# A change to a kernel

A Trainium2 kernel in raw Bass. Each change is traced through the code before it is run; then its result is given, and at the end why.

## The inputs

From the reference program:

~~~python
kernel_name = 'mk_gnn_resnorm_d2_gnn_r8_0d7f06'
~~~

The reference program's inputs, by name, type and shape:

~~~text
x: float32 [12500, 128]
src: int32 [212500]
dst: int32 [212500]
edge_attr_128: float32 [212500, 128]
L0_gnn_WQ: float32 [128, 128]
L0_gnn_WK: float32 [128, 128]
L0_gnn_WV: float32 [128, 128]
L0_gnn_WE: float32 [128, 128]
L0_gnn_bn_gamma: float32 [128]
L0_gnn_bn_beta: float32 [128]
L1_gnn_W: float32 [128, 128]
L1_gnn_att_src: float32 [128]
L1_gnn_att_dst: float32 [128]
L1_gnn_bias_gat: float32 [128]
L1_gnn_W1: float32 [128, 128]
L1_gnn_b1: float32 [128]
L1_gnn_g1: float32 [128]
L1_gnn_be1: float32 [128]
L1_gnn_W2: float32 [128, 128]
L1_gnn_b2: float32 [128]
L1_gnn_g2: float32 [128]
L1_gnn_be2: float32 [128]
~~~

## The kernel

This version passes the check below. Parts that the changes do not touch are left out, as marked.

~~~python
from contextlib import ExitStack
import concourse.bass as bass
from concourse import mybir
F32 = mybir.dt.float32
I32 = mybir.dt.int32
ALU = mybir.AluOpType
ACT = mybir.ActivationFunctionType
AX = mybir.AxisListType.X
P = 128
D = 128
H = 8
DH = D // H
N = 12500
E = 212500
G = 512
NG = -(-N // G)
NP = NG * G
T = G // P
CE = 512
K = CE // P
U, V = 8, 16
B = 8
STAGES = 3
NC = -(-(-(-E // CE)) // V) * V
CR = 104
CJ = NC // CR
W = 64
SG = N // NG
# ... lines 29 to 31 left out
SHIFTS = N // W + 1
# ... lines 33 to 43 left out
assert V % U == 0 and U == B and NG * SG == N and (NG - 5) % 4 == 0 and CR * CJ == NC and LAST <= P and NG % 2 == 1
WQ, WK, WV, WE, W1G, WM1, WM2 = range(7)
(GAMMA0, BETA0, ASRC, ADST, BGAT, B1, G1, BE1, B2, G2, BE2) = range(11)
class Steps:
    def __init__(self, eng, sem, start=0):
        self.eng, self.sem, self.start, self.n = eng, sem, start, 0
    def ordered(self, ins):
        self.n += 1
        ins.then_inc(self.sem, 1)
        self.eng.wait_ge(self.sem, self.start + self.n)
def alone(eng, passed):
    eng.sem_inc(passed, 1)
def lead(eng, sems, by):
    for sem in sems:
        eng.sem_inc(sem, by)
def counted(nc, ctx, m, name):
    m["used"].append(ctx.enter_context(nc.semaphore(name)))
    return m["used"][-1]
def over_groups(eng, body):
    with eng.Fori(0, NG // 2) as turn:
        body(turn * 2, 0)
        body(turn * 2 + 1, 1)
    body(NG - 1, 0)
def over_groups_ahead(eng, body, slots=2):
    with eng.Fori(0, (NG - 5) // slots) as turn:
        for s in range(slots):
            body(turn * slots + s, s)
    for g in range(NG - 5, NG):
        body(g, g % slots)
def exists(g):
    return not isinstance(g, int) or g < NG
def over_chunks(eng, body, last, slots):
    turns = last // slots - 1
    with eng.Fori(0, turns) as turn:
        for u in range(slots):
            body(turn * slots + u, u, False)
    for c in range(turns * slots, last):
        body(c, c % slots, True)
def over_far_windows(eng, m, body):
    most = eng.value_load(m["base_row"][FAR_ROW:FAR_ROW + 1, NC:NC + 1], min_val=0, max_val=N - 1)
    with eng.If(most >= W):
        with eng.register() as visit:
            eng.reg_mov(visit, 0)
            def windows(c):
                reach = eng.value_load(m["base_row"][FAR_ROW:FAR_ROW + 1, bass.ds(c, 1)], min_val=0, max_val=N - 1)
                with eng.If(reach >= W):
                    with eng.Fori(1, reach // W + 1) as j:
                        eng.reg_add(visit, visit, 1)
                        body(c, j, eng.snap(visit, min_val=1, max_val=NC * SHIFTS))
            with eng.Fori(0, NC - 1) as c:
                windows(c)
            windows(NC - 1)
def window_base(nc, eng, m, c, j):
# ... lines 97 to 102 stand in the diff
    entry = ap[bass.ds(i, 1)]
    return entry.rearrange("a p k d -> p (a k) d") if len(ap.shape) == 4 else entry.rearrange("a p k -> p (a k)")
def before(i, slot, each, slots):
    return (i - slot) * (each // slots)
def landed(i, slot, each, slots):
    return before(i, slot, each, slots) + each
def build(nc, xt, xk, src_cols, dst_rows, dst_cols, edges, weights, vectors, out):
    with ExitStack() as ctx:
        def sb(name, shape, dt=F32):
            return ctx.enter_context(nc.sbuf_tensor(name, shape, dt))
        def dram(name, shape, dt=F32):
            return nc.dram_tensor(name, shape, dt, kind="Internal").ap()
        m = {}
        m["q_table"] = dram("q_table", [NP, D])
        m["kv_table"] = dram("kv_table", [NP, 2 * D])
        m["xl_table"] = dram("xl_table", [NP, ROW1])
        m["ad_row"] = dram("ad_row", [NP])
        m["x1t_table"] = dram("x1t_table", [P, NP])
        m["den_rows"] = dram("den_rows", [H, NP])
        m["inv_rows"] = dram("inv_rows", [H, NP])
        m["den_row1"] = dram("den_row1", [NP])
        m["inv_row1"] = dram("inv_row1", [NP])
        m["base_table"] = dram("base_table", [NC], I32)
        m["far_table"] = dram("far_table", [NC], I32)
        m["acc"] = sb("acc", [P, 2, NP])
        m["dst_local"] = sb("dst_local", [P, NC, K])
        m["base_row"] = sb("base_row", [P, NC + 1], I32)
        m["w"] = sb("w", [P, 7, D])
        m["vec"] = sb("vec", [P, 11])
        m["ident"] = sb("ident", [P, P])
        m["iota"] = sb("iota", [P, W])
        m["shifts"] = sb("shifts", [P, SHIFTS])
        m["used"] = []
        m["passed"] = ctx.enter_context(nc.semaphore("passed"))
        m["rows_in"] = [ctx.enter_context(nc.semaphore(f"rows_in{i}")) for i in range(V)]
        m["power"] = sb("power", [P, T])
        edges0(nc, m, xk, src_cols, dst_rows, dst_cols, edges, weights, vectors)
        far_windows0(nc, m, src_cols, edges)
        m["third"] = sb("third", [P, NP])
        nodes0(nc, m, xt)
        edges1(nc, m, src_cols)
        far_windows1(nc, m, src_cols)
        nodes1(nc, m, out)
def edges0(nc, m, xk, src_cols, dst_rows, dst_cols, edges, weights, vectors):
    with ExitStack() as ctx:
        sem = lambda name: counted(nc, ctx, m, name)
        sb = lambda name, shape, dt=F32: ctx.enter_context(nc.sbuf_tensor(name, shape, dt))
        ps = lambda name, shape: ctx.enter_context(nc.psum_tensor(name, shape, F32))
        acc = m["acc"]
# ... lines 152 to 158 left out
        rows = acc[0:CR, 0, 0:CJ * CE].rearrange("p (j e) -> p j e", e=CE)
        low = acc[0:CR, 0, CJ * CE:2 * CJ * CE].rearrange("p (j e) -> p j e", e=CE)
        rows_i = acc[0:CR, 0, 2 * CJ * CE:3 * CJ * CE].bitcast(I32).rearrange("p (j e) -> p j e", e=CE)
        cols_i = acc[:, 0, 3 * CJ * CE:3 * CJ * CE + NC * K].bitcast(I32).rearrange("p (c k) -> p c k", k=K)
        nodes_x = acc[:, 1, :].rearrange("p (g k q) -> p g k q", k=T, q=P)
# ... lines 164 to 177 left out
        kv_in = m["rows_in"][0:U]
        hot_ready, turned, copied = sem("hot_ready"), sem("hot_turned"), sem("hot_copied")
        spread, gated, scored = sem("spread"), sem("gated"), sem("scored")
        weighed, valued, summed, added = sem("weighed"), sem("valued"), sem("summed"), sem("added")
        mult, clear = sem("mult"), sem("cleared")
        idx = sb("idx", [P, 2, B * K], I32)
        eat = sb("eat", [P, 4, CE])
        qw = sb("qw", [W, 4, D])
        kv = sb("kv_g", [P, U, K, 2 * D])
# ... lines 187 to 197 left out
        block = ctx.enter_context(nc.Block())
        @block.sync
        def _(sp):
            sp.dma_start(rows_i, dst_rows.rearrange("(p j) e -> p j e", j=CJ)).then_inc(rows_in, 16)
            sp.dma_start(cols_i, dst_cols).then_inc(cols_in, 16)
            def load_src(first, i):
                sp.dma_start(idx[:, i], src_cols[:, bass.ds(first, B * K)]).then_inc(src_in[i], 16)
            def load_edges(c, u):
                sp.dma_start(eat[:, u % 4], edges[bass.ds(c, 1)].rearrange("a d e -> d (a e)")).then_inc(edge_in[u % 4], 16)
            def load_window(c, u):
                base = sp.value_load(m["base_row"][0:1, bass.ds(c, 1)], min_val=0, max_val=N - 1)
                sp.dma_start(qw[:, u % 4], m["q_table"][bass.ds(base, W), :]).then_inc(window_in[u % 4], 16)
            load_src(0, 0)
            load_src(B * K, 1)
# ... lines 212 to 220 left out
            sp.dma_start(m["base_row"][0:1, 0:NC], m["base_table"].unsqueeze(0)).then_inc(base_back, 16)
            sp.dma_start(m["base_row"][FAR_ROW:FAR_ROW + 1, 0:NC], m["far_table"].unsqueeze(0)).then_inc(base_back, 16)
            sp.dma_start(base_all_i[:], m["base_table"].partition_broadcast(P)).then_inc(base_back, 16)
# ... lines 224 to 233 left out
            for u in range(4):
                load_window(u, u)
            def body(c, v, peeled):
                sp.wait_ge(spread, c + 1 + LEAD)
                if not (peeled and c + 4 >= NC):
                    load_edges(c + 4, v)
                    load_window(c + 4, v)
                if v % B == 5 and not (peeled and c + 11 >= NC):
                    sp.wait_ge(kv_in[7], landed(c, v % U, 16 * K, U))
                    load_src((c - v) * K + (v // B + 2) * (B * K), v // B)
            over_chunks(sp, body, NC, V)
        @block.gpsimd
        def _(pool):
            nc.gpsimd.memset(m["ident"][:], 0.0).then_inc(ident_zero, 1)
            pool.wait_ge(ident_zero, 1)
            nc.gpsimd.affine_select(out=m["ident"][:], in_=m["ident"][:], compare_op=ALU.not_equal, fill=1.0,
                                    base=0, pattern=[[-1, P]], channel_multiplier=1).then_inc(made, 1)
            nc.gpsimd.iota(m["iota"][:], pattern=[[1, W]], base=0, channel_multiplier=0,
                           allow_small_or_imprecise_dtypes=True).then_inc(made, 1)
            nc.gpsimd.iota(m["shifts"][:], pattern=[[W, SHIFTS]], base=0, channel_multiplier=0,
# ... lines 254 to 256 left out
            nc.gpsimd.memset(acc[:, 0], 0.0).then_inc(clear, 1)
            def gather(c, v, last=False):
                u, i = v % U, v // B
                if u == 0:
                    pool.wait_ge(src_in[i], landed(c, v, 16, V))
                alone(pool, m["passed"])
                for k in range(-(-LAST // P) if last else K):
                    nc.gpsimd.indirect_dma_start(
                        out=kv[:, u, k], out_offset=None, in_=m["kv_table"],
                        in_offset=bass.IndirectOffsetOnAxis(ap=idx[:, i, u * K + k:u * K + k + 1],
# ... lines 267 to 269 left out
            for u in range(U):
                gather(u, u)
            def body(c, v, peeled):
                pool.wait_ge(summed, c + 1 + LEAD)
                gather(c + U, (v + U) % V, peeled and c + U == NC - 1)
            over_chunks(pool, body, NC - U, V)
# ... lines 276 to 278 left out
        def _(pe):
            lead(pe, [spread, summed], LEAD)
            wkv = m["w"][:, WK:WV + 1, :].rearrange("p a d -> p (a d)")
            pe.wait_ge(weights_in, 32)
            for g in range(NG):
                for piece, (first, end) in enumerate(XK_PIECES):
                    if g == first:
# ... lines 286 to 306 left out
            def spread_out(c, u, first=False):
                b = u % 2
                pe.wait_ge(edge_in[u % 4], landed(c, u % 4, 16, 4))
                if not first:
# ... lines 311 to 313 left out
                pe.wait_ge(window_in[u % 4], landed(c, u % 4, 16, 4))
# ... lines 315 to 317 left out
                mm.then_inc(spread, 1)
# ... lines 319 to 330 left out
            def body(c, u, peeled):
                if not (peeled and c + 2 >= NC):
                    turn(c + 2, (u + 2) % U)
                if not (peeled and c + 1 >= NC):
                    spread_out(c + 1, (u + 1) % U)
                sum_up(c, u)
            over_chunks(pe, body, NC, U)
        @block.scalar
        def _(act):
            act.dma_start(m["w"][:], weights).then_inc(weights_in, 16)
            for piece, (first, end) in enumerate(XK_PIECES):
                act.dma_start(acc[:, 1, first * G:end * G], xk[:, first * G:end * G]).then_inc(xk_in[piece], 16)
# ... lines 343 to 357 left out
            def copy_out(c, u, first=False):
                b = u % 2
                act.wait_ge(turned, c + 1)
                if not first:
                    act.wait_ge(spread, c - 1 + LEAD)
                nc.scalar.copy(hott[:, b], ps_hott[0:W, b]).then_inc(copied, 1)
            def weigh(c, u, first=False):
                b = u % 2
                act.wait_ge(scored, c + 1)
                if not first:
                    act.wait_ge(summed, c - 1 + LEAD)
                nc.scalar.activation(pex[:, b].rearrange("p k (h d) -> p (k h) d", d=DH),
                                     score[:, b].unsqueeze(2).to_broadcast([P, K * H, DH]), ACT.Exp).then_inc(weighed, 1)
            copy_out(0, 0, True)
            copy_out(1, 1, True)
            weigh(0, 0, True)
            def body(c, u, peeled):
                if not (peeled and c + 2 >= NC):
                    copy_out(c + 2, (u + 2) % U)
                if not (peeled and c + 1 >= NC):
                    weigh(c + 1, (u + 1) % U)
            over_chunks(act, body, NC, U)
        @block.vector
        def _(dve):
# ... lines 382 to 389 left out
            do(nc.vector.tensor_tensor(far_f[0:CR, :], far_f[0:CR, :], base_f[0:CR, :], ALU.subtract))
# ... lines 391 to 396 left out
            do(nc.vector.tensor_tensor(m["dst_local"][:], m["dst_local"][:],
                                       base_all[:].unsqueeze(2).to_broadcast([P, NC, K]), ALU.subtract))
            reach = far_row[FAR_ROW:FAR_ROW + 1]
            do(nc.vector.tensor_copy(reach[:, 0:NC], m["base_row"][FAR_ROW:FAR_ROW + 1, 0:NC]))
            do(nc.vector.tensor_reduce(reach[:, NC:NC + 1], reach[:, 0:NC], AX, ALU.max))
            do(nc.vector.tensor_copy(m["base_row"][FAR_ROW:FAR_ROW + 1, NC:NC + 1], reach[:, NC:NC + 1]))
# ... lines 403 to 405 left out
            def one_hot(c, u):
                nc.vector.tensor_tensor(hot[:, u % 4],
                                        m["dst_local"][:, bass.ds(c, 1), :].rearrange("p a k -> p (a k)")
# ... lines 409 to 411 left out
            def attend(c, u):
                b = u % 2
                short = 16 * (K - -(-LAST // P)) if isinstance(c, int) and c == NC - 1 else 0
                flat = lambda v: v.rearrange("p k d -> p (k d)")
                dve.wait_ge(spread, c + 1 + LEAD)
                dve.wait_ge(kv_in[u], landed(c, u, 16 * K, U) - short)
# ... lines 418 to 431 left out
            def add_up(c, u):
                b = u % 2
                base = dve.value_load(m["base_row"][0:1, bass.ds(c, 1)], min_val=0, max_val=N - 1)
                window = acc[:, 0:2, bass.ds(base, W)]
                dve.wait_ge(summed, c + 1 + LEAD)
                dve.wait_ge(added, c + LEAD)
                nc.vector.tensor_tensor(window, window, ps_sum[:, b, 0:2 * W].rearrange("p (a w) -> p a w", w=W),
# ... lines 439 to 443 left out
            nc.vector.memset(acc[:, 1], ATTN_EPS).then_inc(clear, 1)
# ... lines 445 to 447 left out
            def body(c, u, peeled):
                if not (peeled and c + 3 >= NC):
                    one_hot(c + 3, (u + 3) % U)
                if not (peeled and c + 1 >= NC):
                    attend(c + 1, (u + 1) % U)
                add_up(c, u)
                if not (peeled and c + 1 >= NC):
                    value(c + 1, (u + 1) % U)
            over_chunks(dve, body, NC, U)
def far_windows0(nc, m, src_cols, edges):
    with ExitStack() as ctx:
        sem = lambda name: counted(nc, ctx, m, name)
        sb = lambda name, shape, dt=F32: ctx.enter_context(nc.sbuf_tensor(name, shape, dt))
        ps = lambda name, shape: ctx.enter_context(nc.psum_tensor(name, shape, F32))
        src_in, edge_in, kv_in = sem("far0_src_in"), sem("far0_edge_in"), sem("far0_kv_in")
        hot_ready, turned, copied = sem("far0_hot_ready"), sem("far0_turned"), sem("far0_copied")
        spread, scored, weighed = sem("far0_spread"), sem("far0_scored"), sem("far0_weighed")
# ... lines 465 to 475 left out
        block = ctx.enter_context(nc.Block())
        @block.sync
        def _(sp):
            def body(c, j, visit):
                sp.dma_start(idx[:], src_cols[:, at(c, K)]).then_inc(src_in, 16)
                base = window_base(nc, sp, m, c, j)
                sp.dma_start(qw[:], m["q_table"][bass.ds(base, W), :]).then_inc(edge_in, 16)
                sp.dma_start(eat[:], edges[bass.ds(c, 1)].rearrange("a d e -> d (a e)")).then_inc(edge_in, 16)
# ... lines 484 to 486 left out
        def _(pool):
            def body(c, j, visit):
                pool.wait_ge(src_in, visit * 16)
                alone(pool, m["passed"])
                for k in range(K):
                    nc.gpsimd.indirect_dma_start(
                        out=kv[:, k], out_offset=None, in_=m["kv_table"],
                        in_offset=bass.IndirectOffsetOnAxis(ap=idx[:, k:k + 1], axis=0)).then_inc(kv_in, 16)
            over_far_windows(pool, m, body)
        @block.tensor
        def _(pe):
            def body(c, j, visit):
# ... lines 499 to 510 left out
                mm.then_inc(spread, 1)
# ... lines 512 to 520 left out
        def _(act):
            def body(c, j, visit):
                act.wait_ge(turned, visit)
                nc.scalar.copy(hott[:], ps_hott[0:W, :]).then_inc(copied, 1)
                act.wait_ge(scored, visit)
                nc.scalar.activation(pex[:].rearrange("p k (h d) -> p (k h) d", d=DH),
                                     score[:].unsqueeze(2).to_broadcast([P, K * H, DH]), ACT.Exp).then_inc(weighed, 1)
            over_far_windows(act, m, body)
        @block.vector
        def _(dve):
            dve.sem_inc(step, 4)
            def body(c, j, visit):
                do = Steps(dve, step, visit * 4).ordered
                do(nc.vector.tensor_tensor(nodes[:], m["iota"][:], m["shifts"][:, bass.ds(j, 1)].to_broadcast([P, W]),
                                           ALU.add))
                nc.vector.tensor_tensor(hot[:], m["dst_local"][:, bass.ds(c, 1), :].rearrange("p a k -> p (a k)")
# ... lines 537 to 539 left out
                dve.wait_ge(spread, visit)
# ... lines 541 to 548 left out
                base = window_base(nc, dve, m, c, j)
                window = m["acc"][:, 0:2, bass.ds(base, W)]
                dve.wait_ge(summed, visit)
                nc.vector.tensor_tensor(window, window, ps_sum[:, 0:2 * W].rearrange("p (a w) -> p a w", w=W),
# ... lines 553 to 555 left out
def batch_norm_scale(nc, do, mv, rstd, scale, shift, gamma, beta):
    do(nc.vector.tensor_tensor(scale, rstd, gamma, ALU.mult))
    do(nc.vector.tensor_tensor(shift, mv[:, 0:1], scale, ALU.mult))
    return nc.vector.tensor_tensor(shift, beta, shift, ALU.subtract)
# ... lines 560 to 570 left out
def nodes0(nc, m, xt):
    with ExitStack() as ctx:
        sem = lambda name: counted(nc, ctx, m, name)
        sb = lambda name, shape, dt=F32: ctx.enter_context(nc.sbuf_tensor(name, shape, dt))
        ps = lambda name, shape: ctx.enter_context(nc.psum_tensor(name, shape, F32))
# ... lines 576 to 589 left out
        acc, third, vec, w = m["acc"], m["third"], m["vec"], m["w"]
        xt_in = [sem(f"xt_in{piece}") for piece in range(len(PIECES))]
        stats = sb("bn_slices", [P, NG, 6])
        mv, scale, shift = sb("bn_mv", [P, 2]), sb("bn_scale", [P, 1]), sb("bn_shift", [P, 1])
# ... lines 594 to 614 left out
        block = ctx.enter_context(nc.Block())
        den = sb("den0", [P, H * NP // P])
        def inverse_back(eng, heads):
            for piece, (first, end) in enumerate(PIECES):
                for h in heads:
                    eng.dma_start(acc[h * DH:(h + 1) * DH, 1, first * G:end * G],
                                  m["inv_rows"][h, first * G:end * G].partition_broadcast(DH)).then_inc(inv_in[piece], 16)
        @block.sync
        def _(sp):
            sp.dma_start(m["den_rows"], acc[0:P:DH, 1, :]).then_inc(den_out, 16)
            for piece, (first, end) in enumerate(PIECES):
                sp.dma_start(third[:, first * G:end * G], xt[:, first * G:end * G]).then_inc(xt_in[piece], 16)
# ... lines 627 to 633 left out
            def body(g, s):
# ... lines 635 to 638 left out
                sp.dma_start(m["ad_row"][at(g, G)].unsqueeze(0), ad[:, s]).then_inc(row_out[s], 16)
# ... lines 640 to 644 left out
        def _(pool):
            for piece, (first, end) in enumerate(PIECES):
                pool.wait_ge(xt_in[piece], 16)
                with pool.Fori(first, end) as g:
                    pool.wait_ge(divided, g + 1)
                    nc.gpsimd.tensor_tensor(acc[:, 0, at(g, G)], acc[:, 0, at(g, G)], third[:, at(g, G)],
# ... lines 651 to 654 left out
            nc.gpsimd.memset(acc[:, 1], 1.0).then_inc(ones_set, 1)
# ... lines 656 to 660 left out
        def _(pe):
# ... lines 662 to 666 left out
            def turn_y(g, s):
                pe.wait_ge(y_ready, g + 1 + LEAD)
                if not (isinstance(g, int) and g < 2):
# ... lines 670 to 698 left out
        def _(act):
# ... lines 700 to 703 left out
            nc.scalar.copy(w1gt[:], ps_x1t[:, 0:D]).then_inc(wt_copied, 1)
            act.wait_ge(scale_ready, 1)
            def batch_norm(g, s):
                if not (isinstance(g, int) and g < 2):
                    act.wait_ge(y_ready, g - 1 + LEAD)
                nc.scalar.activation(hn[:, s], acc[:, 0, at(g, G)], ACT.Identity, bias=shift[:], scale=scale[:]).then_inc(hn_ready, 1)
# ... lines 710 to 716 left out
            def keep_x1t(g, s):
                act.wait_ge(x1_turned, g + 1 + LEAD)
                act.wait_ge(x1t_out[s], before(g, s, 16, 2) + DMA_LEAD)
                nc.scalar.copy(x1t[:, s], ps_x1t[:]).then_inc(x1t_ready, 1)
            def rows_out(g, s):
                act.wait_ge(rows_made, g + 1)
                act.wait_ge(row_out[s], before(g, s, 32, 2) + DMA_LEAD)
                nc.scalar.copy(xl[:, s], ps_xl[:, :, 0:ROW1])
                nc.scalar.copy(ad[:, s], ps_ad[0:1, :]).then_inc(row_ready, 1)
# ... lines 726 to 737 left out
        def _(dve):
# ... lines 739 to 741 left out
            def divide(g):
                part = acc[:, 0, at(g, G)]
                nc.vector.tensor_tensor(part, part, acc[:, 1, at(g, G)], ALU.mult).then_inc(divided, 1)
            def slice_stats(g):
                dve.wait_ge(h_ready, g + 1)
                nc.vector.bn_stats(stats[:, bass.ds(g, 1)].rearrange("p a s -> p (a s)"),
                                   acc[:, 0, at(g, SG)]).then_inc(counted_slices, 1)
            for piece, (first, end) in enumerate(PIECES):
                dve.wait_ge(inv_in[piece], 16 * H)
                if first == 0:
                    divide(0)
                with dve.Fori(max(first, 1), end) as g:
# ... lines 754 to 761 left out
            batch_norm_scale(nc, do, mv[:], dev[:], scale[:], shift[:],
# ... lines 763 to 770 left out
            def add_x(g, s):
                dve.wait_ge(hn_ready, g + 1)
                nc.vector.tensor_tensor(y[:, s], hn[:, s], third[:, at(g, G)], ALU.add).then_inc(y_ready, 1)
# ... lines 774 to 779 left out
                nc.vector.scalar_tensor_tensor(lsh[:, s], lmv[:, :, 0], -1.0, lrs[:], ALU.mult,
                                               ALU.mult).then_inc(ln_ready, 1)
            def take(g):
                dve.wait_ge(logit_made, g + 1)
                dve.wait_ge(hn_ready, g + 1)
                dve.wait_ge(kept, g + LEAD)
                nc.vector.tensor_copy(acc[:, 0, at(g, G)], ps_xlt[:]).then_inc(taken, 1)
                nc.vector.tensor_copy(logit[:], ps_logit[:]).then_inc(taken, 1)
                dve.wait_ge(taken, 2 * g + 2 + LEAD)
                nc.vector.scalar_tensor_tensor(third[:, at(g, G)], logit[:], SLOPE, logit[:], ALU.mult, ALU.max).then_inc(kept, 1)
            add_x(0, 0)
            add_x(1, 1)
            node_moments(0, 0)
            add_x(2, 0)
            statistics(0, 0)
            node_moments(1, 1)
            def body(g, s):
                if exists(g + 1):
                    statistics(g + 1, 1 - s)
                if exists(g + 3):
                    add_x(g + 3, 1 - s)
                if exists(g + 2):
                    node_moments(g + 2, s)
                take(g)
            over_groups_ahead(dve, body)
            dve.wait_ge(kept, NG + LEAD)
def edges1(nc, m, src_cols):
    with ExitStack() as ctx:
        sem = lambda name: ctx.enter_context(nc.semaphore(name))
        sb = lambda name, shape, dt=F32: ctx.enter_context(nc.sbuf_tensor(name, shape, dt))
        ps = lambda name, shape: ctx.enter_context(nc.psum_tensor(name, shape, F32))
        src_in = [sem(f"src1_in{i}") for i in range(2)]
        ad_in = [sem(f"ad_in{u}") for u in range(U)]
        xl_in = m["rows_in"]
        past = [16 * K * (NC // U) - (16 * (K - 1) if u == U - 1 else 0) if u < U else 0 for u in range(V)]
        summed_logit, leaky, off_ready, masked = sem("summed_logit"), sem("leaky"), sem("off_ready"), sem("masked")
        largest, turned, column = sem("largest"), sem("max_turned"), sem("max_column")
        spread, max_step, shifted = sem("max_spread"), sem("max_step"), sem("shifted")
        weighed, summed, rescaled, added, set_up = sem("weighed1"), sem("summed1"), sem("rescaled"), sem("added1"), sem("set_up")
        max_written, slots_summed = sem("max_written"), sem("slots_summed")
        idx = sb("idx1", [P, 2, B * K], I32)
        adw = sb("adw", [P, U, W])
        xg = sb("xg", [P, V, K, ROW1])
        ones = m["w"][:, WQ]
        raw = sb("raw", [P, 4, K, W])
        off = sb("off", [P, K, W])
# ... lines 826 to 859 stand in the diff
                sp.sem_clear(finished)
        @block.gpsimd
        def _(pool):
            def gather(c, u, last=False):
                if u % B == 0:
                    pool.wait_ge(src_in[u // B], landed(c, u, 16, V))
                alone(pool, m["passed"])
                for k in range(-(-LAST // P) if last else K):
                    nc.gpsimd.indirect_dma_start(
                        out=xg[:, u, k], out_offset=None, in_=m["xl_table"],
                        in_offset=bass.IndirectOffsetOnAxis(ap=idx[:, u // B, u % B * K + k:u % B * K + k + 1],
                                                            axis=0)).then_inc(xl_in[u], 16)
            for u in range(V):
                gather(u, u)
            def body(c, u, peeled):
                pool.wait_ge(summed, c + 1 + LEAD)
                gather(c + V, u, peeled and c + V == NC - 1)
            over_chunks(pool, body, NC - V, V)
        @block.tensor
        def _(pe):
            lead(pe, [summed], LEAD)
            def turn_top(c, u):
                pe.wait_ge(largest, c + 1)
                alone(pe, m["passed"])
                nc.tensor.transpose(ps_top[0:W, u % 2, 0:P], top[:, u % 2], m["ident"][:]).then_inc(turned, 1)
            def spread_max(c, u):
                pe.wait_ge(column, c + 1)
                nc.tensor.matmul(ps_max[:, u % 2, 0:W], col[:, u % 2:u % 2 + 1].to_broadcast([W, P]),
                                 m["ident"][0:W, 0:W], start=True, stop=True).then_inc(spread, 1)
            def sum_up(c, u):
                b = u % 2
                pe.wait_ge(slots_summed, c + 1)
                for k in range(K):
                    nc.tensor.matmul(ps_sum[:, b, 0:W], xg[:, u, k, 0:D], pw[:, b, k], start=(k == 0), stop=(k == K - 1))
                nc.tensor.matmul(ps_sum[:, b, W:2 * W], ones, pws[:, b], start=True, stop=True).then_inc(summed, 1)
            for c in range(3):
                turn_top(c, c)
                spread_max(c, c)
            turn_top(3, 3)
            sum_up(0, 0)
            def body(c, u, peeled):
                if not (peeled and c + 3 >= NC):
                    spread_max(c + 3, (u + 3) % V)
                if not (peeled and c + 4 >= NC):
                    turn_top(c + 4, (u + 4) % V)
                if not (peeled and c + 1 >= NC):
                    sum_up(c + 1, (u + 1) % V)
            over_chunks(pe, body, NC, V)
        @block.scalar
        def _(act):
# ... lines 910 to 921 stand in the diff
                    act.wait_ge(weighed, c - 3 + LEAD)
                act.wait_ge(ad_in[u % U], landed(c, u % U, 16, U))
                short = 16 * (K - -(-LAST // P)) if isinstance(c, int) and c == NC - 1 else 0
                act.wait_ge(xl_in[u], landed(c, u, 16 * K, V) + past[u] - short)
                for k in range(K):
                    last = nc.scalar.activation(raw[:, u % 4, k], adw[:, u % U], ACT.Identity, bias=xg[:, u, k, D:D + 1])
                last.then_inc(summed_logit, 1)
            for c in range(4):
                logits(c, c, True)
            weigh(0, 0, True)
            weigh(1, 1, True)
            logits(4, 4)
            def body(c, u, peeled):
                if not (peeled and c + 2 >= NC):
                    weigh(c + 2, (u + 2) % V)
                if not (peeled and c + 5 >= NC):
                    logits(c + 5, (u + 5) % V)
            over_chunks(act, body, NC, V)
        @block.vector
        def _(dve):
            nc.vector.memset(ones, 1.0).then_inc(set_up, 1)
            nc.vector.tensor_copy(ps_iota, m["iota"][:]).then_inc(set_up, 1)
            dve.wait_ge(set_up, 2)
            def find_off(c, u):
                t = raw[:, u % 4]
                dve.wait_ge(summed_logit, c + 1)
                nc.vector.scalar_tensor_tensor(lg[:, u % 4], t, SLOPE, t, ALU.mult, ALU.max).then_inc(leaky, 1)
                nc.vector.tensor_tensor(off[:], m["dst_local"][:, bass.ds(c, 1), :].rearrange("p a k -> p (a k)")
                                        .unsqueeze(2).to_broadcast([P, K, W]),
                                        ps_iota.unsqueeze(1).to_broadcast([P, K, W]),
                                        ALU.not_equal).then_inc(off_ready, 1)
            def mask(c, u):
                t = lg[:, u % 4]
                dve.wait_ge(off_ready, c + 1)
                dve.wait_ge(leaky, c + 1)
                nc.vector.scalar_tensor_tensor(t, off[:], MASKED, t, ALU.mult, ALU.add).then_inc(masked, 1)
            def find_top(c, u):
                dve.wait_ge(masked, c + 1)
                nc.vector.tensor_reduce(top[:, u % 2], lg[:, u % 4].rearrange("p k w -> p w k"), AX,
                                        ALU.max).then_inc(largest, 1)
            def max_column(c, u):
# ... lines 963 to 990 stand in the diff
                return window
            def add_up(c, u, window):
                dve.wait_ge(rescaled, c + 1)
# ... lines 994 to 1005 stand in the diff
                find_top(c, c)
                if c == 2:
                    max_column(c, c)
# ... lines 1009 to 1025 stand in the diff
                if not done(1):
                    sum_slots(c + 1, (u + 1) % U)
                dve.wait_ge(added, c + 1)
            over_chunks(dve, body, NC, U)
def far_windows1(nc, m, src_cols):
    with ExitStack() as ctx:
        sem = lambda name: ctx.enter_context(nc.semaphore(name))
        sb = lambda name, shape, dt=F32: ctx.enter_context(nc.sbuf_tensor(name, shape, dt))
        ps = lambda name, shape: ctx.enter_context(nc.psum_tensor(name, shape, F32))
        ones_set = sem("far1_ones_set")
        src_in, ad_in, xl_in = sem("far1_src_in"), sem("far1_ad_in"), sem("far1_xl_in")
        summed_logit, largest, turned = sem("far1_summed_logit"), sem("far1_largest"), sem("far1_turned")
        column, spread, shifted = sem("far1_column"), sem("far1_spread"), sem("far1_shifted")
        weighed, summed, added, step = sem("far1_weighed"), sem("far1_summed"), sem("far1_added"), sem("far1_step")
        idx = sb("far1_idx", [P, K], I32)
        adw = sb("far1_adw", [P, W])
        xg = sb("far1_xg", [P, K, ROW1])
        nodes = sb("far1_nodes", [P, W])
        ones = sb("far1_ones", [P, P])
        lg, off, pw = sb("far1_lg", [P, K, W]), sb("far1_off", [P, K, W]), sb("far1_pw", [P, K, W])
        top, newm, drop, fade = (sb(f"far1_{n}", [P, W]) for n in ("top", "newm", "drop", "fade"))
        col = sb("far1_col", [W, 1])
        ps_top, ps_max, ps_sum = ps("far1_ps_top", [P, G]), ps("far1_ps_max", [P, G]), ps("far1_ps_sum", [P, CE])
        acc, third = m["acc"], m["third"]
        block = ctx.enter_context(nc.Block())
        @block.sync
        def _(sp):
            def body(c, j, visit):
                sp.dma_start(idx[:], src_cols[:, at(c, K)]).then_inc(src_in, 16)
                base = window_base(nc, sp, m, c, j)
                sp.dma_start(adw[:], m["ad_row"][bass.ds(base, W)].partition_broadcast(P)).then_inc(ad_in, 16)
                sp.wait_ge(added, visit)
            over_far_windows(sp, m, body)
        @block.gpsimd
        def _(pool):
            def body(c, j, visit):
                pool.wait_ge(src_in, visit * 16)
                alone(pool, m["passed"])
                for k in range(K):
                    nc.gpsimd.indirect_dma_start(
                        out=xg[:, k], out_offset=None, in_=m["xl_table"],
                        in_offset=bass.IndirectOffsetOnAxis(ap=idx[:, k:k + 1], axis=0)).then_inc(xl_in, 16)
            over_far_windows(pool, m, body)
        @block.tensor
        def _(pe):
            pe.wait_ge(ones_set, 1)
            def body(c, j, visit):
# ... lines 1073 to 1076 left out
                nc.tensor.matmul(ps_max[:, 0:W], col[:].to_broadcast([W, P]), m["ident"][0:W, 0:W],
                                 start=True, stop=True).then_inc(spread, 1)
# ... lines 1079 to 1086 left out
        def _(act):
            def body(c, j, visit):
                act.wait_ge(ad_in, visit * 16)
                act.wait_ge(xl_in, visit * (16 * K))
                for k in range(K):
                    last = nc.scalar.activation(lg[:, k], adw[:], ACT.Identity, bias=xg[:, k, D:D + 1])
                last.then_inc(summed_logit, 1)
                base = window_base(nc, act, m, c, j)
                act.wait_ge(shifted, visit)
                nc.scalar.activation(fade[:], drop[:], ACT.Exp)
                nc.scalar.copy(third[:, bass.ds(base, W)], newm[:])
                nc.scalar.activation(pw[:], lg[:], ACT.Exp).then_inc(weighed, 1)
            over_far_windows(act, m, body)
        @block.vector
        def _(dve):
            nc.vector.memset(ones[:], 1.0).then_inc(ones_set, 1)
            dve.sem_inc(step, 6)
            def body(c, j, visit):
                do = Steps(dve, step, visit * 6).ordered
                do(nc.vector.tensor_tensor(nodes[:], m["iota"][:], m["shifts"][:, bass.ds(j, 1)].to_broadcast([P, W]),
                                           ALU.add))
                do(nc.vector.tensor_tensor(off[:], m["dst_local"][:, bass.ds(c, 1), :].rearrange("p a k -> p (a k)")
# ... lines 1109 to 1116 left out
                base = window_base(nc, dve, m, c, j)
                running = third[:, bass.ds(base, W)]
                dve.wait_ge(spread, visit)
                do(nc.vector.tensor_tensor(newm[:], running, ps_max[:, 0:W], ALU.max))
                nc.vector.tensor_tensor(drop[:], running, newm[:], ALU.subtract)
                nc.vector.tensor_tensor(lg[:], lg[:], newm[:].unsqueeze(1).to_broadcast([P, K, W]),
                                        ALU.subtract).then_inc(shifted, 1)
                window = acc[:, 0:2, bass.ds(base, W)]
                dve.wait_ge(weighed, visit)
                do(nc.vector.tensor_tensor(window, window, fade[:].unsqueeze(1).to_broadcast([P, 2, W]), ALU.mult))
                dve.wait_ge(summed, visit)
                nc.vector.tensor_tensor(window, window, ps_sum[:, 0:2 * W].rearrange("p (a w) -> p a w", w=W),
# ... lines 1129 to 1131 left out
def nodes1(nc, m, out):
    with ExitStack() as ctx:
        sem = lambda name: ctx.enter_context(nc.semaphore(name))
        sb = lambda name, shape, dt=F32: ctx.enter_context(nc.sbuf_tensor(name, shape, dt))
        ps = lambda name, shape: ctx.enter_context(nc.psum_tensor(name, shape, F32))
        acc, vec, w = m["acc"], m["vec"], m["w"]
# ... lines 1138 to 1159 left out
        scale, shift, dev = sb("scale1", [P, 2]), sb("shift1", [P, 2]), sb("dev1", [P, 2])
# ... lines 1161 to 1167 left out
        block = ctx.enter_context(nc.Block())
        @block.sync
        def _(sp):
            lead(sp, [*out_stored], DMA_LEAD)
            sp.dma_start(m["den_row1"].unsqueeze(0), acc[0:1, 1, :]).then_inc(den_out, 16)
# ... lines 1173 to 1177 left out
            for piece, (first, end) in enumerate(PIECES):
                sp.dma_start(acc[:, 1, first * G:end * G],
                             m["inv_row1"][first * G:end * G].partition_broadcast(P)).then_inc(inv_in[piece], 16)
            def load(g, s):
                sp.dma_start(x1t[:, s], m["x1t_table"][:, at(g, G)]).then_inc(x1_in[s], 16)
            load(0, 0)
            load(1, 1)
            def body(g, s, ahead=True):
                if ahead:
                    sp.wait_ge(y_ready, g + 1 + LEAD)
                    load(g + 2, s)
# ... lines 1189 to 1206 left out
        def _(pe):
            lead(pe, [*lin, y_turned], LEAD)
            nc.tensor.matmul(ps_y[:, 0, 0, 0:1], w[:, WM1], vec[:, BGAT:BGAT + 1], start=True, stop=True).then_inc(bias_made, 1)
            def linear(layer, source, ready, slots):
                def body(g, s):
                    pe.wait_ge(ready, g + 1)
                    if not (isinstance(g, int) and g < 2):
# ... lines 1214 to 1219 left out
            def turn_y(g, s):
                pe.wait_ge(y_ready, g + 1 + LEAD)
                if not (isinstance(g, int) and g < 2):
# ... lines 1223 to 1228 left out
        def _(act):
            lead(act, [lin_out[0], normed], LEAD)
            act.wait_ge(bias_ready, 1)
            def bias_out(g, s):
                act.wait_ge(lin[0], g + 1 + LEAD)
                nc.scalar.activation(acc[:, 0, at(g, SG)], ps_lin[:, s, 0:SG], ACT.Identity,
# ... lines 1235 to 1237 left out
            def hidden(g, s):
                if not (isinstance(g, int) and g < 2):
                    act.wait_ge(lin[1], g - 1 + LEAD)
                nc.scalar.activation(r[:, s, 0:SG], acc[:, 0, at(g, SG)], ACT.Relu, bias=shift[:, 0:1],
# ... lines 1242 to 1244 left out
            def last_relu(g, s):
                if not (isinstance(g, int) and g < 2):
                    act.wait_ge(y_ready, g - 1 + LEAD)
                nc.scalar.activation(r[:, s], acc[:, 1, at(g, G)], ACT.Relu, bias=shift[:, 1:2],
# ... lines 1249 to 1264 left out
        def _(dve):
# ... lines 1266 to 1272 left out
            def divide(g, s):
                if not (isinstance(g, int) and g < 4):
                    dve.wait_ge(lin[0], g - 3 + LEAD)
                nc.vector.tensor_tensor(quot[:, s], acc[:, 0, at(g, SG)], acc[:, 1, at(g, SG)],
                                        ALU.mult).then_inc(divided, 1)
            def slice_stats(layer, g):
                dve.wait_ge(lin_out[layer], g + 1 + LEAD)
                nc.vector.bn_stats(stats[:, bass.ds(g, 1)].rearrange("p a s -> p (a s)"),
                                   acc[:, layer, at(g, SG)]).then_inc(stat[layer], 1)
            def scales(layer):
# ... lines 1283 to 1287 left out
                batch_norm_scale(nc, do,
                                 mv[:, layer], dev[:, layer:layer + 1], scale[:, layer:layer + 1], shift[:, layer:layer + 1],
# ... lines 1290 to 1296 left out
            def first(g, s):
# ... lines 1298 to 1300 left out
            over_groups_ahead(dve, first, 4)
            scales(0)
            def second_bias(g, s):
                dve.wait_ge(lin[1], g + 1 + LEAD)
                nc.vector.tensor_scalar(acc[:, 1, at(g, SG)], ps_lin[:, s, 0:SG], vec[:, B2:B2 + 1], None,
# ... lines 1306 to 1313 left out
            def add_x1(g, s):
                dve.wait_ge(h_ready, g + 1)
                dve.wait_ge(x1_in[s], landed(g, s, 16, 2))
# ... lines 1317 to 1339 left out
def kernel(**inputs):
# ... lines 1341 to 1345 left out
    x = np.pad(np.asarray(inputs["x"]), ((0, NP - N), (0, 0)))
# ... lines 1347 to 1363 left out
    return result.results[0]["out"][:N]
~~~

## The check

Each version is built for the chip and then run in the instruction-level simulator with its race detector on. The run must end, and the outputs must be finite and agree with the reference within bounds. A version can fail by a data race, a semaphore race, a deadlock, NaN or inf, wrong values, a read of memory that it has not written, or a refusal by the build. The simulator fills memory that was never written with NaN and refuses most reads of bytes that still belong to an earlier tile.

## Change 1, to the kernel above

~~~diff
--- before.py
+++ after.py
@@ -97,6 +97,12 @@
     base = eng.value_load(m["base_row"][0:1, bass.ds(c, 1)], min_val=0, max_val=N - 1)
     return nc.s_assert_within(base + j * W, 0, N - 1, skip_runtime_bounds_check_because="j*64 is at most the chunk's "
                               "largest destination less base[c]")
+def base_registers(eng, ctx, n, name):
+    return [ctx.enter_context(eng.register(name=f"{name}{i}")) for i in range(n)]
+def load_bases(eng, m, regs, c):
+    eng.load(regs, m["base_row"][0:1, bass.ds(c, len(regs))])
+def known_base(nc, eng, reg):
+    return nc.s_assert_within(eng.snap(reg), 0, N - 1, skip_runtime_bounds_check_because="a chunk's base is one of its destinations")
 def at(i, n):
     return bass.ds(i * n, n)
 def row(ap, i):
@@ -826,34 +832,39 @@
         top = sb("top", [P, 2, W])
         col = sb("col", [W, 2])
         newm = sb("newm", [P, 2, W])
-        drop = sb("drop", [P, 2, W])
         pw = sb("pw", [P, 2, K, W])
         pws = sb("pws", [P, 2, W])
         ps_lg = ps("ps_lg", [P, 4, G])
         lg, fade = ps_lg[:, :, 0:K * W].rearrange("p b (k w) -> p b k w", w=W), ps_lg[:, :, K * W:(K + 1) * W]
+        drop = ps_lg[:, :, (K + 1) * W:(K + 2) * W]
         ps_tops = ps("ps_tops", [P, 2, G])
         ps_top, ps_max = ps_tops[:, :, 0:P], ps_tops[:, :, P:P + W]
         ps_sum = ps("ps_sum1", [P, 2, CE // 2])
         ps_iota = ps("ps_iota1", [P, G])[:, 0:W]
+        regs = ctx.enter_context(ExitStack())
         block = ctx.enter_context(nc.Block())
         acc, third = m["acc"], m["third"]
         @block.sync
         def _(sp):
             def load_src(first, i):
                 sp.dma_start(idx[:, i], src_cols[:, bass.ds(first, B * K)]).then_inc(src_in[i], 16)
-            def load_window(c, u):
-                base = sp.value_load(m["base_row"][0:1, bass.ds(c, 1)], min_val=0, max_val=N - 1)
-                sp.dma_start(adw[:, u % U], m["ad_row"][bass.ds(base, W)].partition_broadcast(P)).then_inc(ad_in[u % U], 16)
+            bases = base_registers(sp, regs, U, "sp_base")
+            def load_window(u):
+                base = known_base(nc, sp, bases[u])
+                sp.dma_start(adw[:, u], m["ad_row"][bass.ds(base, W)].partition_broadcast(P)).then_inc(ad_in[u], 16)
             load_src(0, 0)
             load_src(B * K, 1)
+            load_bases(sp, m, bases, 0)
             for u in range(U):
-                load_window(u, u)
+                load_window(u)
             def body(c, u, peeled):
+                if u % U == 0 and not (peeled and c + U >= NC):
+                    load_bases(sp, m, bases, c + U)
                 sp.wait_ge(largest, c + 1)
                 if not (peeled and c + U >= NC):
-                    load_window(c + U, u)
-                if u % B == 4 and not (peeled and c + 12 >= NC):
-                    sp.wait_ge(xl_in[u + 3], landed(c, u, 16 * K, V) + past[u + 3])
+                    load_window(u % U)
+                if u % B == 0 and not (peeled and c + 2 * B >= NC):
+                    sp.wait_ge(xl_in[u + B - 1], landed(c, u, 16 * K, V) + past[u + B - 1])
                     load_src((c - u) * K + (u // B + 2) * (B * K), u // B)
             over_chunks(sp, body, NC, V)
             for finished in m["used"]:
@@ -910,12 +921,10 @@
             lead(act, [weighed], LEAD)
             def weigh(c, u, first=False):
                 b = u % 2
-                base = act.value_load(m["base_row"][0:1, bass.ds(c, 1)], min_val=0, max_val=N - 1)
                 act.wait_ge(shifted, c + 1)
                 if not first:
                     act.wait_ge(summed, c - 1 + LEAD)
-                nc.scalar.copy(third[:, bass.ds(base, W)], newm[:, b]).then_inc(max_written, 1)
-                nc.scalar.activation(fade[:, u % 4], drop[:, b], ACT.Exp)
+                nc.scalar.activation(fade[:, u % 4], drop[:, u % 4], ACT.Exp)
                 nc.scalar.activation(pw[:, b], lg[:, u % 4], ACT.Exp).then_inc(weighed, 1)
             def logits(c, u, first=False):
                 if not first:
@@ -963,28 +972,27 @@
                 b = u % 2
                 dve.wait_ge(turned, c + 1)
                 nc.vector.tensor_reduce(col[:, b:b + 1], ps_top[0:W, b, 0:P], AX, ALU.max).then_inc(column, 1)
-            def new_max(c, u, first=False):
-                b = u % 2
-                base = dve.value_load(m["base_row"][0:1, bass.ds(c, 1)], min_val=0, max_val=N - 1)
-                running = third[:, bass.ds(base, W)]
-                if not first:
+            bases = base_registers(dve, regs, U + 2, "dve_base")
+            def new_max(c, u, j):
+                running = third[:, bass.ds(known_base(nc, dve, bases[j]), W)]
+                dve.wait_ge(spread, c + 1)
+                if not (isinstance(c, int) and c == 0):
                     dve.wait_ge(max_written, c)
-                dve.wait_ge(spread, c + 1)
-                nc.vector.tensor_tensor(newm[:, b], running, ps_max[:, b, 0:W], ALU.max).then_inc(max_step, 1)
+                nc.vector.tensor_tensor(newm[:, u % 2], running, ps_max[:, u % 2, 0:W], ALU.max).then_inc(max_step, 1)
                 return running
             def shift(c, u, running):
                 b = u % 2
                 dve.wait_ge(max_step, c + 1)
-                nc.vector.tensor_tensor(drop[:, b], running, newm[:, b], ALU.subtract)
+                nc.vector.tensor_tensor(drop[:, u % 4], running, newm[:, b], ALU.subtract)
+                nc.vector.tensor_copy(running, newm[:, b]).then_inc(max_written, 1)
                 nc.vector.tensor_tensor(lg[:, u % 4], lg[:, u % 4], newm[:, b].unsqueeze(1).to_broadcast([P, K, W]),
                                         ALU.subtract).then_inc(shifted, 1)
             def sum_slots(c, u):
                 dve.wait_ge(weighed, c + 1 + LEAD)
                 nc.vector.tensor_reduce(pws[:, u % 2], pw[:, u % 2].rearrange("p k w -> p w k"), AX,
                                         ALU.add).then_inc(slots_summed, 1)
-            def rescale(c, u):
-                base = dve.value_load(m["base_row"][0:1, bass.ds(c, 1)], min_val=0, max_val=N - 1)
-                window = acc[:, 0:2, bass.ds(base, W)]
+            def rescale(c, u, j):
+                window = acc[:, 0:2, bass.ds(known_base(nc, dve, bases[j]), W)]
                 dve.wait_ge(weighed, c + 1 + LEAD)
                 nc.vector.tensor_tensor(window, window, fade[:, u % 4].unsqueeze(1).to_broadcast([P, 2, W]),
                                         ALU.mult).then_inc(rescaled, 1)
@@ -994,12 +1002,13 @@
                 dve.wait_ge(summed, c + 1 + LEAD)
                 nc.vector.tensor_tensor(window, window, ps_sum[:, u % 2, 0:2 * W].rearrange("p (a w) -> p a w", w=W),
                                         ALU.add).then_inc(added, 1)
+            load_bases(dve, m, bases[0:2], 0)
             for c in range(2):
                 find_off(c, c)
                 mask(c, c)
                 find_top(c, c)
                 max_column(c, c)
-                shift(c, c, new_max(c, c, c == 0))
+                shift(c, c, new_max(c, c, c))
             for c in range(2, 4):
                 find_off(c, c)
                 mask(c, c)
@@ -1009,17 +1018,19 @@
             sum_slots(0, 0)
             def body(c, u, peeled):
                 done = lambda ahead: peeled and c + ahead >= NC
+                if u == 0:
+                    load_bases(dve, m, bases[0:U] if peeled else bases, c)
                 if not done(3):
                     max_column(c + 3, (u + 3) % U)
                 if not done(4):
                     find_off(c + 4, (u + 4) % U)
                 if not done(2):
-                    running = new_max(c + 2, (u + 2) % U)
+                    running = new_max(c + 2, (u + 2) % U, u + 2)
                 if not done(4):
                     mask(c + 4, (u + 4) % U)
                 if not done(2):
                     shift(c + 2, (u + 2) % U, running)
-                window = rescale(c, u)
+                window = rescale(c, u, u)
                 if not done(4):
                     find_top(c + 4, (u + 4) % U)
                 add_up(c, u, window)
~~~

### Trace

1. The hunks in order.
- Hunk 1 adds `base_registers`, `load_bases` (one `eng.load` of several registers from `base_row[0:1]`) and `known_base` (`snap` with a bound).
- Hunk 2 moves `drop` from SBUF `[P, 2, W]` into `ps_lg` columns `(K+1)*W:(K+2)*W`, slot `u % 4`. SP takes its bases from 8 registers, and `load_src` moves from `u % B == 4` to `u % B == 0`, waiting on `xl_in[u + 7]`.
- Hunk 3 removes from ACT `weigh` the base load and the copy into `third` with its `max_written` increment; `drop` is read at `u % 4`.
- Hunk 4 gives DVE 10 base registers. `shift` gains `tensor_copy(running, newm[:, b])`, which increments `max_written`. `rescale` uses `bases[j]`.
- Hunk 5 loads `bases[0:2]` for the DVE prologue.
- Hunk 6 reloads the DVE bases at `u == 0` and passes `u + 2` and `u` as register indices.

2. Constants. ceil(212500/512) = 416 = 26·16, so NC = 416 and CJ = 4. K = 4, W = 64, U = B = 8, V = 16. `past[7]` subtracts 16·(K−1) = 48, which agrees with one gather in the last chunk.

3. PSUM layout. `ps_lg` is `[P, 4, 512]` fp32, one bank per slot. `lg` holds columns 0:256, `fade` 256:320, `drop` 320:384, all within 512. The allocation does not grow. `drop` is written as fp32, which is a legal PSUM write. The writing instruction has inputs `running` and `newm`, both SBUF from partition 0. ACT reading and writing PSUM in `activation(fade, drop)` is legal. `drop[:, u % 4]` is written in `shift(c)` before `shifted` reaches c+1, and `weigh(c)` waits for that count.

4. Does the moved `drop` bring two engines into one bank? The Trainium skill, "PSUM — Partial Sum Buffer", states that two engines on one bank and quadrant collide, even at disjoint columns.
- DVE writes `drop` of chunk c in bank c % 4. The previous ACT access there is `weigh(c-4)`.
- `find_off(c)` waits `summed_logit ≥ c+1`, and `logits(c)` first waits `weighed ≥ c-3+LEAD`, the end of `weigh(c-4)`. `find_off(c)` is issued two bodies before `shift(c)`, so ACT has left the bank.
- ACT `weigh(c)` ends with the `weighed` increment. DVE `rescale(c)` reads `fade` after `weighed ≥ c+1+LEAD`.
- `find_off(c+4)` re-enters the bank behind `summed_logit ≥ c+5`, which again follows `weigh(c)`. The bank is handed over by semaphore each time.

5. Does the write of `drop` have its own completion signal? It carries no increment; `shifted` sits on the third instruction of `shift`. In the passing version it was the second, on the same engine. The reader is ACT, behind `shifted`. The same page gives the VectorE queue as strict FIFO, so the increment on the later DVE instruction is what covers the earlier write.

6. The new copy and its neighbours on DVE.
- The instruction before it, `tensor_tensor(drop, running, newm)`, reads `running`; the copy then overwrites `running` with no wait between them. Is this an unordered pair? It is a write after a read on one in-order engine. The Trainium skill, "VectorE: DVE Perf Modes", warns of a same-engine read after a write, where the writer's tail has not landed. Here the reader comes first and streams its input before the next instruction streams its output. For the write-after-read case the Trainium skill does not say more, so a residual doubt stays with this pair.
- The copy reads `newm[:, b]`, written by `new_max(c)` and guarded by `dve.wait_ge(max_step, c + 1)` at the head of `shift`.
- `new_max(c+1)` reads a window of `third` that can overlap the one just written. It waits `max_written ≥ c+1`, the copy of chunk c, which closes the read after write.
- Counts: `new_max(0)` skips the wait, `new_max(1)` waits 1 after `shift(0)`, `new_max(2)` waits 2, `new_max(415)` waits 415 after copies 0 to 414. Each count is produced earlier in DVE's own order, so none can block.
- `newm[:, b]` is rewritten by `new_max(c+2)`; its readers are now all on DVE, and `new_max(c+1)` has already waited for the copy of chunk c.

7. Waits removed with the ACT copy: none; `shifted` and `summed` waits remain in `weigh`. `far_windows1` reads `third` in a later block, and the writer is an engine instruction inside this block as before.

8. SP bases. The prologue loads bases 0..7 and issues windows 0..7. Body c = 0 loads bases 8..15, and bodies 0..7 use `bases[u % 8]` for chunks 8..15. Body 8 loads 16..23. Turns = 416/16 − 1 = 25, so c = 400..415 is peeled. Body 400 loads 408..415, within `NC + 1` columns; body 408 has c + 8 ≥ 416 and skips both load and windows. Each `snap` is taken at its use, after the load of that group. The slot `u % U` and the wait on `largest` are unchanged in effect.

9. The earlier `load_src`. At c = 0, u = 0 it overwrites `idx[:, 0]` with columns for chunks 16..23, after `xl_in[7] ≥ landed(0, 0, 64, 16) + past[7]`, chunk 7's gathers.
- Before the change it also stood behind `largest ≥ 5`, covering chunks 0..4; chunks 5 and 6 were covered only through chunk 7. Now it stands behind `largest ≥ 1`, and chunks 1..6 rest on chunk 7 in the same way.
- Can chunk 7 land while chunk 3's gather still needs its indices? The Trainium skill, "DMA: Bandwidth & Descriptors", says Q7 cores generate these descriptors, and that when a later descriptor of a queue completes an earlier one has finished reading. All gathers come from the one Pool queue, so their index reads precede chunk 7's completion.
- Deadlock? Chunk 7 and chunk 15 are gathered in Pool's prologue. At c = 16, SP waits for chunk 23, gathered after `summed ≥ 8+LEAD` from indices loaded at c = 0. Windows up to chunk 23 were issued by body 15, so chunks through 7 complete.
- At c = 392 it waits for chunk 399 and loads columns for 408..415. At c = 400, c + 16 ≥ 416 skips. The number of loads per half equals the old count (old last: c = 396).
- `src_in[0]` goes from 16 to 32 only after chunk 7 landed, which follows Pool's wait for 16.

10. DVE bases. The prologue uses `bases[0]`, `bases[1]` for chunks 0 and 1. Turns = 416/8 − 1 = 51; each turn loads c..c+9, at most 400..409. `new_max(c+2)` uses index u+2 ≤ 9 and `rescale(c)` index u. The peeled turn loads 8 values, 408..415; `done(2)` stops at u = 5, index 7, chunk 415. `running` and `window` are made and used inside one body, so no snapped value crosses a reload. Whether ten live registers and a ten-register load fit the builder's limits the Trainium skill does not say.

11. Weighing. No certain fault was found: indices, counts and bank hand-overs all close on printed lines. The riskiest new access is the copy into `running`; its read by the next chunk is closed by `dve.wait_ge(max_written, c)`, and its overwrite of the preceding read rests on DVE's in-order queue. Next come the earlier overwrite of `idx`, closed by the wait on `xl_in[u + B - 1]`, and the register budget. The forecast is a pass.

Verdict before the run: it passes the check (chance of passing: 62 in 100).

### Result

The version failed with a data race.

~~~text
RaceCondition: Single-core race (core 0)
WRITE(third) without proper synchronization with prior op READ(third) which is DVE instruction #3374, but this WRITE is only synchronized with DVE instructions through #3373.
Prior Instruction I-6833 : DVE TensorTensor wait:S[max_step]>=1 out=[dt.float32@ps_lg_set+320:[[2048, 128], [1, 64]]] in=[dt.float32@third_set:R[DVE_tmp_6830][[12800, 128], [1, 64]], dt.float32@newm_set:[[128, 128], [1, 64]]] op=AluOpType.subtract 
Current Instruction I-6834 : DVE TensorCopy out=[dt.float32@third_set:R[DVE_tmp_6830][[12800, 128], [1, 64]]] in=[dt.float32@newm_set:[[128, 128], [1, 64]]]  update:S[max_written]++1
~~~

## Trying a fix

Step 6 names this pair but lets in-order issue stand for ordering. In the first `shift`, I-6833, the `drop` subtract and DVE instruction #3374, reads `running` from `third`. I-6834, the added `tensor_copy`, overwrites it. The last wait, `max_step` >= 1, covers DVE only through #3373, and I-6833 has no increment. The added copy line set off the fault in every chunk. The copy needs a wait on completion of the read. Placed after the `lg` subtract, it can wait for `shifted` at c + 1, an increment issued after the read and already required by ACT. `max_written` stays on the copy for the next `new_max`.

~~~diff
--- before.py
+++ after.py
@@ -985,7 +985,8 @@
                 dve.wait_ge(max_step, c + 1)
                 nc.vector.tensor_tensor(drop[:, u % 4], running, newm[:, b], ALU.subtract)
-                nc.vector.tensor_copy(running, newm[:, b]).then_inc(max_written, 1)
                 nc.vector.tensor_tensor(lg[:, u % 4], lg[:, u % 4], newm[:, b].unsqueeze(1).to_broadcast([P, K, W]),
                                         ALU.subtract).then_inc(shifted, 1)
+                dve.wait_ge(shifted, c + 1)
+                nc.vector.tensor_copy(running, newm[:, b]).then_inc(max_written, 1)
             def sum_slots(c, u):
                 dve.wait_ge(weighed, c + 1 + LEAD)
~~~

`shifted` rises once per chunk, so the new wait counts the `lg` subtract of chunk c and the `drop` read before it. It cannot block, because DVE has already issued that increment. `new_max(c+1)` still waits for the copy, which also protects `newm`. No space or semaphore is added. The remaining risk is a hidden race in the earlier `idx` overwrite or trouble with the register loads; a pass is likely. Chance of passing: 85 in 100.

The patched version passed the check.

The pass confirms that the wait on `shifted` orders the read before the copy; the patched version was not run on a chip. The patch cures the fault and keeps the copy on DVE and every other part of the change. The wait also covers the `lg` subtract, whose completion is slightly more than the pair needs. The earlier `idx` overwrite and the register loads passed together with the rest.

## Why change 1 failed

The rule that decides the case comes from the message: a write must be synchronized with a prior read of the same bytes, on the same engine too. Before the change, ACT `weigh` wrote `third` behind `act.wait_ge(shifted, c + 1)`, so a semaphore lay between read and overwrite.

Harm on a chip is unsettled. The Trainium skill, "VectorE: DVE Perf Modes", measures stale data for a same-engine read after write, and says that an instruction that is not held starts earlier; this pair is a write after a read.

The trace in hindsight. Step 6 found the pair and let it go: "the reader comes first and streams its input before the next instruction streams its output." That let FIFO issue stand for the read ending before the next write begins. The doubt it kept was right, yet step 11 ranked the pair as resting "on DVE's in-order queue" and forecast a pass.

Step 7's "Waits removed with the ACT copy: none" missed that the ACT copy stood behind `shifted`, an ordering the moved copy lost. In `take`, the DVE rewrite of `logit` waits on `kept`, guarding the same kind of pair.

Step 6 also rests the reuse of `newm[:, b]` on the wait in `new_max(c+1)` for the copy of chunk c. In the failing version the `lg` subtraction after that copy still reads `newm[:, b]`, and the wait for the copy of chunk c does not cover it. Other DVE waits before the rewrite do, among them the wait for `max_step` at c + 2 in `shift(c+1)`, because `new_max(c+1)` is issued after that subtraction. In the patched version the copy comes last, so the wait in `new_max(c+1)` does cover it.

Step 9 stretches the page's ordering of reads, given for one queue of one DMA engine, to "the one Pool queue"; its conclusion stands here, since the full count of chunk 7's gathers needs all 16 engines.

To carry over. When a write moves onto the engine that reads the same bytes just before it, list the semaphore waits that ordered it on the old engine and check that a wait covering that read still precedes it. DVE queue order alone does not satisfy the race detector for a write after a read.
